# A change to a kernel

A Trainium2 kernel in raw Bass for eight cores. Each change is traced through the code before it is run; then its result is given, and at the end why.

## The inputs

From the reference program:

~~~python
kernel_name = 'mk_recurrent_d1_jaxref_2048_0c05b8'
def setup_inputs(seed: int = 0):
    np.random.seed(seed)
    _w = jnp.asarray
    def _L0_attn_setup():
        import jax, jax.numpy as jnp
        import numpy as np
        B, N, E = (4, 4096, 2048)
        H_DIM = 2048
        HEADS = 16
        DH = H_DIM // HEADS
        LN_EPS = 1e-05
        def _heads(t):
            b, n, _ = t.shape
            return t.reshape(b, n, HEADS, DH).transpose(0, 2, 1, 3)
        def _layernorm(x, g, b):
            mu = jnp.mean(x, axis=-1, keepdims=True)
            var = jnp.mean(jnp.square(x - mu), axis=-1, keepdims=True)
            return (x - mu) * jax.lax.rsqrt(var + LN_EPS) * g + b
        key = jax.random.key(seed)
        ks = jax.random.split(key, 10)
        s = 1.0 / np.sqrt(E)
        so = 1.0 / np.sqrt(H_DIM)
        return {'x': jax.random.normal(ks[0], (B, N, E), jnp.float32), 'Wqk': jax.random.normal(ks[1], (E, H_DIM), jnp.float32) * s, 'bqk': jnp.zeros((H_DIM,), jnp.float32), 'Wv': jax.random.normal(ks[2], (E, H_DIM), jnp.float32) * s, 'bv': jnp.zeros((H_DIM,), jnp.float32), 'Wu': jax.random.normal(ks[3], (E, H_DIM), jnp.float32) * s, 'bu': jnp.zeros((H_DIM,), jnp.float32), 'Wo': jax.random.normal(ks[4], (H_DIM, E), jnp.float32) * so, 'bo': jnp.zeros((E,), jnp.float32), 'ln_g': jnp.ones((H_DIM,), jnp.float32), 'ln_b': jnp.zeros((H_DIM,), jnp.float32)}
    _L0_attn_in = _L0_attn_setup()
    def _L0_ffn_setup():
        import jax, jax.numpy as jnp
        import numpy as np
        E = 8
        TOP_K = 2
        D = 2048
        F_E = 8192 // E
        EPS = 1e-06
        SCALE = E / TOP_K
        key = jax.random.key(seed)
        ks = jax.random.split(key, 6)
        B, S = (2, 2048)
        std = 0.02
        return {'hidden_states': jax.random.normal(ks[0], (B, S, D), jnp.float32), 'router_w': jax.random.normal(ks[1], (E, D), jnp.float32) * std, 'norm_w': jnp.ones((D,), jnp.float32), 'gate_w': jax.random.normal(ks[2], (E, D, F_E), jnp.float32) * std, 'up_w': jax.random.normal(ks[3], (E, D, F_E), jnp.float32) * std, 'down_w': jax.random.normal(ks[4], (E, F_E, D), jnp.float32) * std}
    _L0_ffn_in = _L0_ffn_setup()
    _d = {
        "L0_attn_x": _L0_attn_in["x"],
        "L0_attn_Wqk": _L0_attn_in["Wqk"],
        "L0_attn_bqk": _L0_attn_in["bqk"],
        "L0_attn_Wv": _L0_attn_in["Wv"],
        "L0_attn_bv": _L0_attn_in["bv"],
        "L0_attn_Wu": _L0_attn_in["Wu"],
        "L0_attn_bu": _L0_attn_in["bu"],
        "L0_attn_Wo": _L0_attn_in["Wo"],
        "L0_attn_bo": _L0_attn_in["bo"],
        "L0_attn_ln_g": _L0_attn_in["ln_g"],
        "L0_attn_ln_b": _L0_attn_in["ln_b"],
        "L0_ffn_router_w": _L0_ffn_in["router_w"],
        "L0_ffn_norm_w": _L0_ffn_in["norm_w"],
        "L0_ffn_gate_w": _L0_ffn_in["gate_w"],
        "L0_ffn_up_w": _L0_ffn_in["up_w"],
        "L0_ffn_down_w": _L0_ffn_in["down_w"],
    }
    _x0 = _d["L0_attn_x"]
    _d["L0_attn_x"] = jax.random.normal(jax.random.fold_in(jax.random.key(seed), 1), (8, 4096, 2048), dtype=_x0.dtype)
    del _x0
    return _d
~~~

## The kernel

This version passes the check below. Parts that the changes do not touch are left out, as marked.

~~~python
import numpy as np
import concourse.bass as bass
import concourse.mybir as mybir
from concourse.bass_utils import run_bass_kernel_spmd
F32 = mybir.dt.float32
BF16 = mybir.dt.bfloat16
I32 = mybir.dt.int32
AF = mybir.ActivationFunctionType
ALU = mybir.AluOpType
AX = mybir.AxisListType
NCORES = 8
D = 2048
SEQ = 4096
NT = SEQ // 128
KC = D // 128
# ... lines 16 to 18 left out
QVP = 8
NPASS = QVP + 4
NP = NT // 2
QVPAIRS = QVP * NP
PAIRS = NPASS * NP
BIG = 16
SMALL = 7
NTILE = BIG + SMALL
ORDER = sum([[2 * j, 2 * j + 1, BIG + j] for j in range(SMALL)], []) + [2 * SMALL, 2 * SMALL + 1]
NSUB = [4 if k < BIG else 2 for k in ORDER]
# ... lines 29 to 39 left out
XNT, W1, W0, XA, WK = 0, 131072, 147456, 163840, 188416
# ... lines 41 to 47 left out
YS = [(i, DN[i] + NSUB[i] * dc) for i in range(NTILE) for dc in range(4)]
WO_AT = sorted([(i, 8) for i in range(1, NTILE - 1) if NSUB[i] == 4] + [(1, 10), (4, 10)])
# ... lines 50 to 54 left out
def y_turn(group):
    count = [0] * 4
    for i, first in YS:
        s = (first // 2) % 4
        count[s] += 1
        if first <= group < first + NSUB[i]:
# ... lines 61 to 69 stand in the diff
        return nc.dram_tensor(name, shape, F32, kind="ExternalInput").ap()
    x_d = ext("x", [SEQ, D])
    wqk_d = ext("wqk", [D, D])
# ... lines 73 to 78 left out
    bo_d = ext("bo", [D])
    lng_d = ext("lng", [D])
    lnb_d = ext("lnb", [D])
    rw_d = ext("rw", [NE, D])
    nw_d = ext("nw", [D])
    gw_d = ext("gw", [NE, D, FE])
    uw_d = ext("uw", [NE, D, FE])
    dw_d = ext("dw", [NE, FE, D])
# ... lines 87 to 93 stand in the diff
    wall3 = wall.rearrange("(e p k) (c f) -> e k p c f", e=NE, p=128, k=CHUNKS, c=FC)
    def sb(name, shape, dtype):
        return nc.alloc_sbuf_tensor(name, shape, dtype).ap()
    def at(name, off, shape, dtype):
        return nc.alloc_sbuf_tensor_at(name, shape, dtype, offset=SB_END - REGION + off).ap()
    id_bf = sb("id_bf", [128, 128], BF16)
    id_f32 = sb("id_f32", [128, 128], F32)
    iot = sb("iot", [128, 128], F32)
    tri = sb("tri", [128, 128], BF16)
    ones_sq = sb("ones_sq", [128, 128], BF16)
    ones_f = sb("ones_f", [128, 32], F32)
    neg_half = sb("neg_half", [128, NT], F32)
    pos_half = sb("pos_half", [128, NT], F32)
    rwnT = sb("rwnT", [128, KC * 8], BF16)
# ... lines 108 to 111 left out
    rstd = sb("rstd", [128, 2], F32)
    lg_all = sb("lg_all", [128, NT * 8], F32)
    i_row = sb("i_row", [128, 128], F32)
    i_col = sb("i_col", [128, 1], F32)
    thr = sb("thr", [128, 16], F32)
    w8 = sb("w8", [128, 8], F32)
    i16 = sb("i16", [128, 16], F32)
    j8 = sb("j8", [128, 8], F32)
    pj8 = sb("pj8", [128, 8], F32)
    p12 = sb("p12", [128, 1], F32)
    cw = sb("cw", [128, 2 * NT], F32)
    slot_i = sb("slot_i", [128, 2 * NT], I32)
    widx = sb("widx", [128, NTILE], I32)
    tokidx = sb("tokidx", [128, TABC], I32)
# ... lines 126 to 133 stand in the diff
    nw8 = at("nw8", XNT + 4096 * 26, [8, D], F32)
    w_f32 = at("w_f32", XNT + 4096 * 8, [128, KC * 512], F32)
    x_sb = [at(f"x{i}", o, [128, D], F32)
            for i, o in enumerate((XA, XA + 8192, XNT + 4096 * 28, XNT + 4096 * 30))]
    xn_sb = [at(f"xn{i}", XA + 16384 + 4096 * i, [128, D], BF16) for i in range(2)]
    qvf = at("qvf", WK, [128, 1024], F32)
    el = at("el", WK + 4096, [128, 512], F32)
    q_bf = [at(f"q{i}", WK + 6144 + 1024 * i, [128, 512], BF16) for i in range(2)]
# ... lines 142 to 148 stand in the diff
    r_eq = rt_tile("r_eq", 1)
    r_m1 = rt_tile("r_m1", 2)
    r_m2 = rt_tile("r_m2", 3)
# ... lines 152 to 191 left out
    xgT = [at(f"xgT{i}", 49152 + 16384 * i, [128, KC * 512], BF16) for i in range(2)]
    wo_sb = at("wo", 81920, [128, KC * D], BF16)
    xg = at("xg", W0, [128, 4 * D], BF16)
    aT = [at(f"aT{i}", XA + 8192 * i, [128, FC * 512], BF16) for i in range(2)]
    sg = [at(f"sg{i}", XA + 16384 + 2048 * i, [128, 512], F32) for i in range(2)]
    yb = at("yb", WK, [128, 8 * 512], F32)
    x_t = [at(f"xt{i}", 8192 * i, [128, D], F32) for i in range(2)]
    y1 = [at("y1_0", 16384, [128, D], F32), at("y1_1", 24576, [128, D], F32), at("y1_2", WK, [128, D], F32)]
    y2 = [at("y2_0", 32768, [128, D], F32), at("y2_1", 40960, [128, D], F32)]
    m_sb = at("m", 49152, [128, D], F32)
# ... lines 202 to 211 stand in the diff
    def bank(i):
        return PS[:, 512 * i:512 * (i + 1)]
    def bank_bf(i):
        return PSB[:, 1024 * i:1024 * (i + 1)]
    kv_ps = bank(4)[:, 0:256]
    qt_ps = bank_bf(7)[:, 0:512]
    def lg_ps(t):
        o = 256 + 8 * (t % 2)
        return bank(7)[:, o:o + 8]
    sem = nc.alloc_semaphore
    def two(name):
        return [sem(f"{name}{i}") for i in range(2)]
    const_rdy, id_rdy, rwn_rdy, rwT_mm, rwT_rdy = (
        sem("const_rdy"), sem("id_rdy"), sem("rwn_rdy"), sem("rwT_mm"), sem("rwT_rdy"))
    rw_ld, wf_ld, wf_rdy = sem("rw_ld"), two("wf_ld"), sem("wf_rdy")
    x_ld = [sem(f"x_ld{i}") for i in range(4)]
    xn_st, w_ld, b_ld, conv = two("xn_st"), two("w_ld"), two("b_ld"), two("conv")
    st_rdy, mv_rdy, ve_rdy, rstd_rdy = sem("st_rdy"), sem("mv_rdy"), sem("ve_rdy"), sem("rstd_rdy")
    xn_rdy, xt_mm, xt_ev = sem("xn_rdy"), sem("xt_mm"), sem("xt_ev")
    mm_done, lg_mm, lg_ev = sem("mm_done"), sem("lg_mm"), sem("lg_ev")
# ... lines 232 to 238 stand in the diff
    xgt_mm, xgt_ev = sem("xgt_mm"), sem("xgt_ev")
# ... lines 240 to 256 stand in the diff
            slot, _, before = x_slot(t)
            if before >= 0:
                sp.wait_ge(xn_rdy, before + 1)
            sp.dma_start(out=x_sb[slot], in_=x_d[128 * t:128 * (t + 1), :]
                         ).then_inc(x_ld[slot], 16)
        def store_xn(t):
            sp.wait_ge(xn_rdy, t + 1)
            sp.dma_start(out=xn_s[128 * t:128 * (t + 1), :], in_=xn_sb[t % 2]
                         ).then_inc(xn_st[t % 2], 16)
        def load_bias(g):
            if g >= 2:
                sp.wait_ge(qv_ev, NP * (g - 1))
            b = bias[g % 2]
            if g < QVP:
                c = slice(256 * g, 256 * (g + 1))
                sp.dma_start(out=b[:, 0:256], in_=bqk_d[c].partition_broadcast(128)
                             ).then_inc(b_ld[g % 2], 16)
                sp.dma_start(out=b[:, 256:512], in_=bv_d[c].partition_broadcast(128)
                             ).then_inc(b_ld[g % 2], 16)
# ... lines 276 to 281 stand in the diff
            sp.wait_ge(qt_ev, P + 1)
            sp.dma_start(out=qt_s[2 * j:2 * j + 2, :, 256 * g:256 * (g + 1)].rearrange("t p n -> p t n"),
                         in_=qt_sb[P % 2].rearrange("p (t n) -> p t n", t=2)
                         ).then_inc(qt_st[P % 2], 16)
        def load_first_columns(h):
            w = w_f32.rearrange("p (c n) -> p c n", c=KC)[:, 8 * h:8 * (h + 1), :]
            for wd, o in ((wqk_d, 0), (wv_d, 256)):
                sp.dma_start(out=w[:, :, o:o + 256],
# ... lines 290 to 295 left out
        sp.dma_start(out=rw_sb, in_=rw_d).then_inc(rw_ld, 16)
        sp.dma_start(out=nw8, in_=nw_d.partition_broadcast(8)).then_inc(rw_ld, 16)
# ... lines 298 to 308 left out
        for P in range(QVPAIRS):
            g, j = divmod(P, NP)
# ... lines 311 to 318 left out
        for P in range(QVPAIRS, PAIRS):
            g, j = divmod(P, NP)
            if P == QVPAIRS:
# ... lines 322 to 332 stand in the diff
            sp.dma_start(out=qt_t[t % 2], in_=qt_s[t]).then_inc(qtt_ld[t % 2], 16)
# ... lines 334 to 340 stand in the diff
            sp.dma_start(out=x_t[t % 2], in_=x_d[128 * t:128 * (t + 1), :]
                         ).then_inc(xt_ld[t % 2], 16)
# ... lines 343 to 357 stand in the diff
                first_of_output()
            for dc in range(4):
                k = DN[i] + n * dc
                sp.wait_ge(y_ev, k + n)
                sp.dma_start(
                    out=y_s[SLOT0[i]:SLOT0[i] + 128 * n, 512 * dc:512 * (dc + 1)
                            ].rearrange("(j p) d -> p j d", p=128),
                    in_=yb[:, 512 * (k % 8):512 * (k % 8 + n)].rearrange("p (j d) -> p j d", j=n)
                ).then_inc(y_st[y_turn(k)[0]], 16)
        sp.wait_ge(dn_mm, DN[NTILE])
        load_qt(2)
# ... lines 369 to 385 stand in the diff
                gp.wait_ge(mm_done, NP * (g - 1))
            w = w_sb[g % 2].rearrange("p (c n) -> p c n", c=KC)
            if g < QVP:
# ... lines 389 to 392 left out
            else:
                k = g - QVP
# ... lines 395 to 397 left out
        def convert(i):
            e, k = divmod(i, CHUNKS)
# ... lines 400 to 409 left out
        def gather_x(i):
            n, c0 = NSUB[i], SLOT0[i] // 128
            if i == 0:
                gp.wait_ge(tok_rdy, 1)
                gp.wait_ge(mm_done, NP * (NPASS - 1))
                for k in range(2):
                    gp.wait_ge(xn_st[k], 16 * (NT // 2))
            else:
                gp.wait_ge(xgt_mm, XG[i])
            for j in range(n):
                gp.indirect_dma_start(
                    out=xg[:, D * j:D * (j + 1)], out_offset=None, in_=xn_s,
                    in_offset=bass.IndirectOffsetOnAxis(ap=tokidx[:, c0 + j:c0 + j + 1], axis=0)
                ).then_inc(xg_ld, 16)
        gp.memset(neg_half, -0.5)
# ... lines 425 to 431 stand in the diff
        gp.iota(w8, [[-1, 8]], base=8, channel_multiplier=0, allow_small_or_imprecise_dtypes=True)
        gp.iota(i16, [[1, 16]], channel_multiplier=0, allow_small_or_imprecise_dtypes=True)
        gp.iota(j8, [[1, 8]], channel_multiplier=0, allow_small_or_imprecise_dtypes=True)
        gp.iota(pj8, [[1, 4], [0, 2]], base=16, channel_multiplier=0,
                allow_small_or_imprecise_dtypes=True)
        gp.iota(p12, [[0, 1]], channel_multiplier=CHUNKS, allow_small_or_imprecise_dtypes=True)
        gp.iota(iot, [[1, 128]], channel_multiplier=-1, allow_small_or_imprecise_dtypes=True
                ).then_inc(const_rdy)
        def row_scale(t):
            gp.wait_ge(mv_rdy, t + 1)
            s = slice(t % 2, t % 2 + 1)
# ... lines 443 to 455 left out
        for P in range(NP, PAIRS - 8):
# ... lines 457 to 459 left out
            if P == QVPAIRS:
# ... lines 461 to 464 left out
                gp.tensor_tensor(r_rr, r_ra, r_rb, ALU.mult).then_inc(rr_step)
# ... lines 466 to 471 left out
        def gather_w(i, k):
            c = CHUNKS * i + k
            if c < RING:
                gp.wait_ge(mm_done, NP * (NPASS - 1) + c + 1)
# ... lines 476 to 487 left out
            gp.wait_ge(conv[i], 16 * (NPIECE // 2))
        for i in range(NTILE):
            for k in range(CHUNKS):
# ... lines 491 to 498 stand in the diff
                        gp.wait_ge(mm_done, PAIRS)
                    gp.dma_start(out=wo_sb[:, D * c:D * (c + 1)], in_=wo_d[128 * c:128 * (c + 1), :]
                                 ).then_inc(wo_ld, 16)
        def gather_y(t):
            if t >= 3:
                gp.wait_ge(t4_rdy, 4 * (t - 2))
            gp.indirect_dma_start(
                out=y1[t % 3], out_offset=None, in_=y_s,
                in_offset=bass.IndirectOffsetOnAxis(ap=slot_i[:, t:t + 1], axis=0)
            ).then_inc(y1_ld[t % 3], 16)
            if t >= 2:
                gp.wait_ge(yc_rdy, t - 1)
            gp.indirect_dma_start(
                out=y2[t % 2], out_offset=None, in_=y_s,
                in_offset=bass.IndirectOffsetOnAxis(ap=slot_i[:, NT + t:NT + t + 1], axis=0)
            ).then_inc(y2_ld[t % 2], 16)
        def row_scale3(t):
            gp.wait_ge(mv3_rdy, t + 1)
            s = slice(t % 2, t % 2 + 1)
            gp.tensor_scalar_add(ve3[:, s], mv3[:, 2 * (t % 2) + 1:2 * (t % 2) + 2], LN_EPS
# ... lines 519 to 543 stand in the diff
        ve.tensor_single_scalar(id_f32, iot, 0.0, ALU.is_equal)
        ve.tensor_single_scalar(tri, iot, 0.0, ALU.is_gt).then_inc(id_rdy)
        def row_stats(t):
# ... lines 547 to 555 left out
        def normalise(t):
            ve.wait_ge(rstd_rdy, t + 1)
            if t >= 2:
                ve.wait_ge(xt_mm, 2 * (t - 1))
                ve.wait_ge(xn_st[t % 2], 16 * (t // 2))
            ve.tensor_scalar(xn_sb[t % 2], x_sb[x_slot(t)[0]], mv_all[:, 2 * t:2 * t + 1],
                             rstd[:, t % 2:t % 2 + 1], ALU.subtract, ALU.mult).then_inc(xn_rdy)
        def evacuate(P):
            g, j = divmod(P, NP)
            b0 = 2 * (P % 2)
            ve.wait_ge(mm_done, P + 1)
            if j == 0:
                ve.wait_ge(b_ld[g % 2], b_target(g))
# ... lines 569 to 574 stand in the diff
                             ALU.add).then_inc(qv_ev)
        q_part = qvf.rearrange("p (i n) -> p i n", i=2)[:, :, 0:256]
        el3 = el.rearrange("p (i n) -> p i n", i=2)
        def q_transposed(P):
            g, j = divmod(P, NP)
            ve.wait_ge(kvt_mm, P + 1)
            if P >= 2:
                ve.wait_ge(qt_st[P % 2], 16 * (P // 2))
            ve.tensor_copy(qt_sb[P % 2], qt_ps).then_inc(qt_ev)
            if j == NP - 1:
                ve.tensor_copy(kv_bf[:, 256 * g:256 * (g + 1)], kv_ps).then_inc(kv_ev)
        def copy_logits(j):
            ve.wait_ge(lg_mm, j + 1)
            ve.tensor_copy(lg_all[:, 16 * j:16 * j + 16], bank(7)[:, 256:272]).then_inc(lg_ev)
# ... lines 589 to 594 left out
        def route(step):
            if step == 0:
                for i in range(2):
                    ve.wait_ge(xn_st[i], 16 * (NT // 2))
                var = mv_all.rearrange("p (t k) -> p t k", k=2)[:, :, 1]
                ve.tensor_single_scalar(r_a, var, LN_EPS, ALU.add).then_inc(rt)
                ve.tensor_scalar(r_b, var, 1.0 + RMS_EPS, LN_EPS * RMS_EPS, ALU.mult, ALU.add
                                 ).then_inc(rt)
            elif step == 1:
                ve.wait_ge(rr_step, 3)
                ve.wait_ge(lg_ev, NP)
# ... lines 606 to 612 left out
            elif step == 2:
# ... lines 614 to 618 left out
                ve.scalar_tensor_tensor(lg, r_m1, -1e30, lg, ALU.mult, ALU.add).then_inc(rt)
# ... lines 620 to 633 left out
            elif step == 4:
                ve.wait_ge(ex_done, 1)
                ve.tensor_single_scalar(r_mw, r_e, 1.0, ALU.add).then_inc(rt)
# ... lines 637 to 639 left out
                ve.tensor_single_scalar(cw[:, 0:NT], r_mw, MOE_SCALE, ALU.mult).then_inc(rt)
                ve.wait_ge(rt, 19)
                ve.tensor_mul(cw[:, NT:2 * NT], cw[:, 0:NT], r_e).then_inc(rt)
            elif step == 5:
                ve.wait_ge(rk_mm, 1)
                ve.tensor_copy(r_cs.rearrange("p (e t) -> p e t", e=8),
                               bank(6)[:, 0:256].rearrange("p (t e) -> p e t", e=8)).then_inc(rt)
# ... lines 647 to 654 left out
                ve.tensor_tensor(t_e(r_rank), t_e(bank(5)[:, 0:256]),
                                 r_cs.rearrange("p (e t) -> p t e", e=8), ALU.add).then_inc(rt)
            elif step == 6:
# ... lines 658 to 667 left out
                ve.scalar_tensor_tensor(r_sg, r_na, -2.0, r_c, ALU.mult, ALU.add).then_inc(rt)
                ve.tensor_tensor_scan(r_cA, ones_f[:, 0:8], r_na, 0.0, ALU.mult, ALU.add).then_inc(rt)
                ve.wait_ge(rt, 35)
                ve.tensor_tensor_scan(r_cS, ones_f[:, 0:8], r_sg, 0.0, ALU.mult, ALU.add).then_inc(rt)
                ve.wait_ge(rt, 37)
            elif step == 7:
                ve.tensor_sub(r_b1, r_cA, r_na).then_inc(rt)
                ve.tensor_scalar(r_ov[:, 0:1], r_cA[:, 7:8], -16.0, 0.0, ALU.add, ALU.max).then_inc(rt)
                ve.wait_ge(rt, 39)
                ve.tensor_single_scalar(r_ov[:, 0:1], r_ov[:, 0:1], 2.0, ALU.mult).then_inc(rt)
                ve.tensor_single_scalar(r_ov[:, 1:2], r_cA[:, 7:8], 2.0, ALU.mult).then_inc(rt)
                ve.tensor_single_scalar(r_b1, r_b1, 512.0, ALU.mult).then_inc(rt)
# ... lines 680 to 682 left out
                ve.tensor_single_scalar(r_a512, r_na, 512.0, ALU.mult).then_inc(rt)
                ve.wait_ge(rt, 44)
            elif step == 8:
                ve.tensor_single_scalar(r_g, r_si, float(SMALL), ALU.is_ge).then_inc(rt)
                ve.tensor_scalar(r_t, r_si, -1.0, -2.0 * BIG, ALU.mult, ALU.add).then_inc(rt)
                ve.wait_ge(rt, 46)
                ve.scalar_tensor_tensor(r_t, r_t, r_ov[:, 1:2], r_g, ALU.add, ALU.mult).then_inc(rt)
                ve.wait_ge(rt, 47)
                ve.scalar_tensor_tensor(r_t, r_t, 2.0 * BIG, r_si, ALU.add, ALU.add).then_inc(rt)
                ve.wait_ge(rt, 48)
                ve.scalar_tensor_tensor(r_db, r_t, 256.0, r_a512, ALU.mult, ALU.subtract).then_inc(rt)
# ... lines 694 to 696 left out
            elif step == 9:
# ... lines 698 to 700 left out
                ve.tensor_tensor(t_e(r_slot), t_e(r_rank), over_t(r_b1), ALU.add).then_inc(rt)
# ... lines 702 to 718 left out
            elif step == 11:
# ... lines 720 to 732 left out
                ve.tensor_scalar(r_cS, r_cS, r_ov[:, 0:1], None, ALU.add).then_inc(tile_rt)
# ... lines 734 to 749 left out
            elif step == 13:
# ... lines 751 to 753 left out
                ve.tensor_scalar(widx, r_ex[:, 0:NTILE], p12, None, ALU.add).then_inc(widx_rdy)
        def slot_rows(n):
# ... lines 756 to 759 left out
            for k in range(4):
# ... lines 761 to 764 left out
                ve.tensor_scalar(oh_hi[n % 2][:, o:o + TABC], i_row[:, 0:TABC], r_hif[:, c:c + 1],
                                 float(c % NT), ALU.is_equal, ALU.mult)
                i = ve.tensor_scalar(oh_hi[n % 2][:, o + TABC:o + 2 * TABC], i_row[:, 0:TABC],
                                     r_hif[:, c:c + 1], i_col, ALU.is_equal, ALU.mult)
            i.then_inc(oh_rdy)
        def slot_tokens():
            ve.wait_ge(tok_mm, NT // 2)
            ve.tensor_copy(r_tk, bank(4)[:, 0:2 * TABC]).then_inc(tile_rt)
# ... lines 773 to 778 stand in the diff
        normalise(1)
        row_stats(2)
# ... lines 781 to 787 left out
        for P in range(PAIRS):
            g, j = divmod(P, NP)
            if 1 <= P <= NP:
                copy_logits(P - 1)
            evacuate(P)
            if P == 0:
                ve.wait_ge(rwT_mm, 1)
                ve.tensor_copy(rwnT, bank(7)[:, 0:128]).then_inc(rwT_rdy)
            if g < QVP:
# ... lines 797 to 803 left out
                if P >= 2:
                    ve.wait_ge(kvt_mm, P - 1)
                ve.scalar_tensor_tensor(q_bf[P % 2].rearrange("p (i n) -> p i n", i=2), el3, -1.0,
                                        q_part, ALU.add, ALU.max).then_inc(q_rdy)
# ... lines 808 to 812 left out
            else:
                if P == QVPAIRS:
                    q_transposed(P - 1)
                if P < QVPAIRS + 14:
                    route(P - QVPAIRS)
                elif P < QVPAIRS + 14 + NT // 2:
# ... lines 819 to 824 stand in the diff
                ve.wait_ge(mv3_rdy, t)
            for q in range(4):
                i = ve.bn_stats(st3[:, 6 * q:6 * q + 6], bank(q))
# ... lines 828 to 869 stand in the diff
                ve.wait_ge(sg_rdy, FC * i + fc + 1)
                if fc == 0 and i >= 2:
                    ve.wait_ge(dn_mm, DN[i - 1])
                ve.tensor_mul(aT[i % 2][:, n * fc:n * (fc + 1)], sg[fc % 2][:, 0:n],
                              bank(2 + fc % 2)[:, 0:n]).then_inc(at_rdy)
            for dc in range(4):
# ... lines 876 to 881 stand in the diff
                    ve.tensor_copy(yb[:, 512 * (k % 8):512 * (k % 8 + 1)], bank(4 + k % 2)).then_inc(y_ev)
                    if i == NTILE - 1:
                        group = dc * NSUB[i] + j
# ... lines 885 to 925 stand in the diff
            se.activation(xnT[:, D * t + 1024 * h:D * t + 1024 * (h + 1)], bank_bf(5 + h), AF.Identity
                          ).then_inc(xt_ev)
        def copy_xg(i, k):
            j, h = divmod(k, 2)
            n = 128 * NSUB[i]
            se.wait_ge(xgt_mm, XG[i] + k + 1)
            if i >= 2 and k == 0:
                se.wait_ge(gu_mm, FC * (i - 1))
            dst = xgT[i % 2][:, 0:KC * n].rearrange("p (c n) -> p c n", c=KC)
            se.activation(dst[:, 8 * h:8 * (h + 1), 128 * j:128 * (j + 1)],
                          bank_bf(6 + h).rearrange("p (c n) -> p c n", c=8), AF.Identity
                          ).then_inc(xgt_ev)
        v_part = qvf.rearrange("p (i n) -> p i n", i=2)[:, :, 256:512]
        def cast_columns(k):
            if k % 2 == 0:
                se.wait_ge(wf_ld[k // 2], 32)
            s = slice(2048 * k, 2048 * (k + 1))
            se.activation(w_sb[0][:, s], w_f32[:, s], AF.Identity).then_inc(wf_rdy)
# ... lines 944 to 947 left out
        for P in range(PAIRS):
# ... lines 949 to 954 left out
            if g < QVP:
                se.wait_ge(el_rdy, P + 1)
                se.activation(el, el, AF.Exp).then_inc(exp_done)
                if P >= 2:
                    se.wait_ge(kvt_mm, P - 1)
                se.activation(v_bf[P % 2].rearrange("p (i n) -> p i n", i=2), v_part, AF.Silu
                              ).then_inc(v_rdy)
            else:
                if P == QVPAIRS + 4:
# ... lines 964 to 974 stand in the diff
                    copy_xg(0, P - (PAIRS - 8))
        for i in range(NTILE):
            n = 128 * NSUB[i]
            for fc in range(FC):
                f = FC * i + fc
                se.wait_ge(gu_mm, f + 1)
                if f >= 2:
                    se.wait_ge(at_rdy, f - 1)
                se.activation(sg[fc % 2][:, 0:n], bank(fc % 2)[:, 0:n], AF.Silu).then_inc(sg_rdy)
            if i + 1 < NTILE:
                for k in range(2 * NSUB[i + 1]):
                    copy_xg(i + 1, k)
        def scale_y(t):
            se.wait_ge(y1_ld[t % 3], 16 * (t // 3 + 1))
            se.activation(y1[t % 3], y1[t % 3], AF.Identity, scale=cw[:, t:t + 1]).then_inc(y1_rdy)
        def silu_y(t):
            se.wait_ge(yc_rdy, t + 1)
            se.activation(y1[t % 3], y1[t % 3], AF.Silu).then_inc(sgy_rdy)
        def copy_zt(t):
            for h in range(2):
                se.wait_ge(zt_mm, 2 * t + h + 1)
                if t >= 2:
# ... lines 997 to 1026 stand in the diff
            for c in range(KC):
                mm = pe.transpose(bank(7)[:, 8 * c:8 * (c + 1)], rw_sb[:, 128 * c:128 * (c + 1)],
                                  id_f32[0:8, 0:8])
# ... lines 1030 to 1058 left out
        def kv_and_qt(P):
            g, j = divmod(P, NP)
            pe.wait_ge(q_rdy, P + 1)
            pe.wait_ge(v_rdy, P + 1)
# ... lines 1063 to 1077 left out
            mm.then_inc(kvt_mm)
# ... lines 1079 to 1090 left out
        for P in range(PAIRS):
# ... lines 1092 to 1110 left out
            if P == QVPAIRS + 5:
                pe.wait_ge(rt, 16)
                pe.matmul(bank(5)[:, 0:256], tri, r_mask, start=True, stop=True)
                pe.matmul(bank(6)[:, 0:256], ones_sq, r_mask, start=True, stop=True).then_inc(rk_mm)
            if QVPAIRS + 15 <= P < QVPAIRS + 15 + NT // 2:
                n = P - QVPAIRS - 15
                pe.wait_ge(oh_rdy, n + 1)
                if n == 0:
                    pe.wait_ge(kv_ev, QVP)
# ... lines 1120 to 1128 left out
        def attend(t):
            if t == 0:
                pe.wait_ge(kv_ev, QVP)
            pe.wait_ge(qtt_ld[t % 2], 16 * (t // 2 + 1))
            if t >= 1:
                pe.wait_ge(m1_rdy, t)
            for h in range(16):
                s = slice(128 * h, 128 * (h + 1))
                mm = pe.matmul(PS[:, s], qt_t[t % 2][:, s], kv_bf[:, s], start=True, stop=True)
            mm.then_inc(att_mm)
        def transpose_z(t):
            pe.wait_ge(z_rdy, t + 1)
            for h in range(2):
                if t >= 1:
                    pe.wait_ge(zt_ev, 2 * t - 1 + h)
                for k in range(8):
                    c = 8 * h + k
                    mm = pe.transpose(bank_bf(6 + h)[:, 128 * k:128 * (k + 1)],
                                      z_bf[:, 128 * c:128 * (c + 1)], id_bf)
                mm.then_inc(zt_mm)
# ... lines 1149 to 1163 stand in the diff
        for i in range(NTILE):
            n = 128 * NSUB[i]
            pe.wait_ge(xgt_ev, XG[i + 1])
            for fc in range(FC):
# ... lines 1168 to 1175 left out
                for c in range(KC):
# ... lines 1177 to 1185 left out
            group = 0
            if i + 1 < NTILE:
                transpose_xg(i + 1, 0)
                transpose_xg(i + 1, 1)
                group = 2
# ... lines 1191 to 1193 left out
            for dc in range(4):
# ... lines 1195 to 1197 left out
                for j in range(NSUB[i]):
                    k = DN[i] + dc * NSUB[i] + j
                    if k >= 2:
                        pe.wait_ge(y_ev, k - 1)
                    for c in range(FC):
                        if k == DN[i]:
                            pe.wait_ge(at_rdy, FC * i + c + 1)
                        mm = pe.matmul(bank(4 + k % 2), aT[i % 2][:, n * c + 128 * j:n * c + 128 * (j + 1)],
                                       w[:, 512 * c:512 * (c + 1)], start=(c == 0), stop=(c == FC - 1))
                    mm.then_inc(dn_mm)
                    if i == NTILE - 1 and dc * NSUB[i] + j == 13:
                        transpose_z(0)
                    if i + 1 < NTILE and group < 2 * NSUB[i + 1]:
# ... lines 1211 to 1217 stand in the diff
                attend(t + 1)
            combine(t, 0)
            combine(t, 1)
# ... lines 1221 to 1224 left out
    tile_rt, widx_rdy = sem("tile_rt"), sem("widx_rdy")
# ... lines 1226 to 1258 left out
~~~

## The check

Each version is built for the chip and then run in the instruction-level simulator with its race detector on. The run must end, and the outputs must be finite and agree with the reference within bounds. A version can fail by a data race, a semaphore race, a deadlock, NaN or inf, wrong values, a read of memory that it has not written, or a refusal by the build. The simulator fills memory that was never written with NaN and refuses most reads of bytes that still belong to an earlier tile.

## Change 1, to the kernel above

~~~diff
--- before.py
+++ after.py
@@ -61,9 +61,11 @@
             return s, count[s]
 Y_STORED = [sum((first // 2) % 4 == s for _, first in YS) for s in range(4)]
 def w_target(g):
-    return b_target(g) - 32 * (g % 2 == 0)
+    if g < QVP:
+        return 32 * (g // 2 + g % 2)
+    return 32 * (QVP // 2 - 1 + g % 2) + 16 * ((g - QVP) // 2 + 1)
 def b_target(g):
-    return 32 * (g // 2 + 1) if g < QVP else 16 * QVP + 16 * ((g - QVP) // 2 + 1)
+    return 32 * (g // 2 + 1) if g < QVP else 16 * QVP + 48 * ((g - QVP) // 2 + 1)
 def build():
     nc = bass.Bass("TRN2", target_bir_lowering=False, dynamic_dma_scratch_size=8192)
     def ext(name, shape):
@@ -87,7 +89,8 @@
     out_d = nc.dram_tensor("out", [SEQ, D], F32, kind="ExternalOutput").ap()
     xn_s = nc.dram_tensor("xn_s", [SEQ, D], BF16, kind="Internal").ap()
     qt_s = nc.dram_tensor("qt_s", [NT, 128, D], BF16, kind="Internal").ap()
-    u_s = nc.dram_tensor("u_s", [NT, 128, D], BF16, kind="Internal").ap()
+    ug_s = nc.dram_tensor("ug_s", [NT, 128, D], BF16, kind="Internal").ap()
+    ub_s = nc.dram_tensor("ub_s", [NT, 128, D], BF16, kind="Internal").ap()
     y_s = nc.dram_tensor("y_s", [SLOTS, D], F32, kind="Internal").ap()
     wall = nc.dram_tensor("wall", [NE * 128 * CHUNKS, 4096], BF16, kind="Internal").ap()
     wall4 = wall.rearrange("(e p k) (c f) -> e k p c f", e=NE, p=128, k=CHUNKS, c=16)
@@ -126,8 +129,7 @@
     mv3 = sb("mv3", [128, 4], F32)
     ve3 = sb("ve3", [128, 2], F32)
     rs3 = sb("rs3", [128, 2], F32)
-    ones_row = sb("ones_row", [1, 128], BF16)
-    bo_r = sb("bo_r", [1, D], BF16)
+    gb1 = sb("gb1", [128, 1024], F32)
     xnT = at("xnT", XNT, [128, NT * D], BF16)
     w_sb = [at("w0", W0, [128, KC * 512], BF16), at("w1", W1, [128, KC * 512], BF16)]
     rw_sb = at("rw_sb", XNT + 4096 * 24, [8, D], F32)
@@ -142,7 +144,9 @@
     v_bf = [at(f"v{i}", WK + 8192 + 1024 * i, [128, 512], BF16) for i in range(2)]
     qt_sb = [at(f"qt{i}", WK + 10240 + 1024 * i, [128, 512], BF16) for i in range(2)]
     bias = [at(f"bias{i}", WK + 12288 + 2048 * i, [128, 512], F32) for i in range(2)]
-    u_bf = [at(f"u{i}", XA + 20480 + 2048 * i, [128, 1024], BF16) for i in range(2)]
+    ug_bf = [at(f"ug{i}", XA + 20480 + 2048 * i, [128, 1024], BF16) for i in range(2)]
+    ub_bf = [at(f"ub{i}", WK + 8192 + 2048 * i, [128, 1024], BF16) for i in range(2)]
+    gb = [gb1, at("gb0", WK + 4096, [128, 1024], F32)]
     def rt_tile(name, k, n=256):
         return at(name, XA + 1024 * k, [128, n], F32)
     lg = rt_tile("lg", 0)
@@ -202,10 +206,11 @@
     zT = [at(f"zT{i}", 57344 + 4096 * i, [128, D], BF16) for i in range(2)]
     qt_t = [at(f"qtt{i}", 65536 + 4096 * i, [128, D], BF16) for i in range(2)]
     z_bf = at("z", 73728, [128, D], BF16)
-    u_t = [at("ut0", 77824, [128, D], BF16), at("ut1", XA + 20480, [128, D], BF16)]
-    g_rep = at("g_rep", W0, [128, D], F32)
-    b_rep = at("b_rep", W0 + 8192, [128, D], F32)
-    o_t = [at(f"o{i}", XA + 8192 * i, [128, D], F32) for i in range(2)]
+    ug_t = [at("ugt0", 77824, [128, D], BF16), at("ugt1", XA + 20480, [128, D], BF16)]
+    ub_t = [at(f"ubt{i}", W0 + 8192 + 4096 * i, [128, D], BF16) for i in range(2)]
+    bo_rep = at("bo_rep", W0, [128, D], F32)
+    o_t = [at("o0", XA, [128, D], F32), at("o1", XA + 8192, [128, D], F32),
+           at("o2", WK + 8192, [128, D], F32)]
     st3 = at("st3", XA + 16384, [128, 24], F32)
     PS = nc.alloc_psum_tensor("PS", [128, 4096], F32).ap()
     PSB = PS.bitcast(BF16)
@@ -232,7 +237,7 @@
     qv_ev, el_rdy, exp_done, q_rdy, v_rdy = (
         sem("qv_ev"), sem("el_rdy"), sem("exp_done"), sem("q_rdy"), sem("v_rdy"))
     kvt_mm, kv_ev, qt_ev = sem("kvt_mm"), sem("kv_ev"), sem("qt_ev")
-    qt_st, u_st = two("qt_st"), two("u_st")
+    qt_st, u_st, ug_rdy = two("qt_st"), two("u_st"), sem("ug_rdy")
     rt, rr_step, rk_mm, ex_done = sem("rt"), sem("rr_step"), sem("rk_mm"), sem("ex_done")
     oh_rdy, tok_mm, tok_rdy = sem("oh_rdy"), sem("tok_mm"), sem("tok_rdy")
     xg_ld, r_ld = sem("xg_ld"), [sem(f"r_ld{i}") for i in range(RING)]
@@ -240,17 +245,16 @@
     gu_mm, sg_rdy, at_rdy, dn_mm, y_ev = (
         sem("gu_mm"), sem("sg_rdy"), sem("at_rdy"), sem("dn_mm"), sem("y_ev"))
     y_st, wo_ld = [sem(f"y_st{i}") for i in range(4)], sem("wo_ld")
-    bo_ld, rep_ld = sem("bo_ld"), sem("rep_ld")
-    qtt_ld, ut_ld, xt_ld, out_st = two("qtt_ld"), two("ut_ld"), two("xt_ld"), two("out_st")
+    bo_ld = sem("bo_ld")
+    qtt_ld, ut_ld, xt_ld = two("qtt_ld"), two("ut_ld"), two("xt_ld")
+    out_st = [sem(f"out_st{i}") for i in range(3)]
     y1_ld, y2_ld = [sem(f"y1_ld{i}") for i in range(3)], two("y2_ld")
-    s_kept = sem("s_kept")
+    s_ev = sem("s_ev")
     att_mm, st3_rdy, mv3_rdy, ve3_rdy, rs3_rdy = (
         sem("att_mm"), sem("st3_rdy"), sem("mv3_rdy"), sem("ve3_rdy"), sem("rs3_rdy"))
-    m1_rdy, m2_rdy, z_rdy, zt_mm, zt_ev = (
-        sem("m1_rdy"), sem("m2_rdy"), sem("z_rdy"), sem("zt_mm"), sem("zt_ev"))
+    m1_rdy, z_rdy, zt_mm, zt_ev = sem("m1_rdy"), sem("z_rdy"), sem("zt_mm"), sem("zt_ev")
     y1_rdy, yc_rdy, sgy_rdy, s_mm, t4_rdy, o_rdy = (
         sem("y1_rdy"), sem("yc_rdy"), sem("sgy_rdy"), sem("s_mm"), sem("t4_rdy"), sem("o_rdy"))
-    KEPT = 2
     ROUTED = 59
     def sync_program(sp):
         def load_x(t):
@@ -276,6 +280,15 @@
             else:
                 c = slice(512 * (g - QVP), 512 * (g - QVP + 1))
                 sp.dma_start(out=b, in_=bu_d[c].partition_broadcast(128)
+                             ).then_inc(b_ld[g % 2], 16)
+                if g == QVP + 1:
+                    sp.wait_ge(kvt_mm, QVPAIRS)
+                elif g >= QVP + 2:
+                    sp.wait_ge(ug_rdy, NP * (g - 1 - QVP))
+                w = gb[g % 2]
+                sp.dma_start(out=w[:, 0:512], in_=lng_d[c].partition_broadcast(128)
+                             ).then_inc(b_ld[g % 2], 16)
+                sp.dma_start(out=w[:, 512:1024], in_=lnb_d[c].partition_broadcast(128)
                              ).then_inc(b_ld[g % 2], 16)
         def store_qt(P):
             g, j = divmod(P, NP)
@@ -322,11 +335,12 @@
                 store_qt(P - 1)
             if j == 1 and g < NPASS - 1:
                 load_bias(g + 1)
-            sp.wait_ge(v_rdy, P + 1)
+            sp.wait_ge(ug_rdy, P - QVPAIRS + 1)
             c = 512 * (g - QVP)
-            sp.dma_start(out=u_s[2 * j:2 * j + 2, :, c:c + 512].rearrange("t p n -> p t n"),
-                         in_=u_bf[P % 2].rearrange("p (t n) -> p t n", t=2)
-                         ).then_inc(u_st[P % 2], 16)
+            for u_d, u in ((ug_s, ug_bf), (ub_s, ub_bf)):
+                sp.dma_start(out=u_d[2 * j:2 * j + 2, :, c:c + 512].rearrange("t p n -> p t n"),
+                             in_=u[P % 2].rearrange("p (t n) -> p t n", t=2)
+                             ).then_inc(u_st[P % 2], 16)
         def load_qt(t):
             if t >= 2:
                 sp.wait_ge(att_mm, t - 1)
@@ -334,7 +348,8 @@
         def load_u(t):
             if t >= 2:
                 sp.wait_ge(z_rdy, t - 1)
-            sp.dma_start(out=u_t[t % 2], in_=u_s[t]).then_inc(ut_ld[t % 2], 16)
+            sp.dma_start(out=ug_t[t % 2], in_=ug_s[t]).then_inc(ut_ld[t % 2], 16)
+            sp.dma_start(out=ub_t[t % 2], in_=ub_s[t]).then_inc(ut_ld[t % 2], 16)
         def load_xt(t):
             if t >= 2:
                 sp.wait_ge(o_rdy, 4 * (t - 1))
@@ -343,15 +358,14 @@
         def first_of_output():
             for i in range(2):
                 sp.wait_ge(qt_st[i], 16 * (QVPAIRS // 2))
-                sp.wait_ge(u_st[i], 16 * (4 * NP // 2))
+                sp.wait_ge(u_st[i], 32 * (4 * NP // 2))
             sp.wait_ge(gu_mm, FC * (NTILE - 1))
             sp.wait_ge(xgt_mm, XG[NTILE])
             load_qt(0)
             load_qt(1)
             load_u(0)
             load_u(1)
-            sp.dma_start(out=g_rep, in_=lng_d.partition_broadcast(128)).then_inc(rep_ld, 16)
-            sp.dma_start(out=b_rep, in_=lnb_d.partition_broadcast(128)).then_inc(rep_ld, 16)
+            sp.dma_start(out=bo_rep, in_=bo_d.partition_broadcast(128)).then_inc(bo_ld, 16)
         for i in range(NTILE):
             n = NSUB[i]
             if i == NTILE - 1:
@@ -369,17 +383,20 @@
         load_u(2)
         load_xt(0)
         load_xt(1)
+        load_qt(3)
+        load_u(3)
         for t in range(NT):
-            if t + 3 < NT:
-                load_qt(t + 3)
-                load_u(t + 3)
-            sp.wait_ge(o_rdy, 4 * (t + 1))
-            sp.dma_start(out=out_d[128 * t:128 * (t + 1), :], in_=o_t[t % 2]
-                         ).then_inc(out_st[t % 2], 16)
+            if t + 4 < NT:
+                load_qt(t + 4)
+                load_u(t + 4)
+            for c, quarters in ((slice(0, D), 4),) if t < NT - 1 else ((slice(0, 1536), 3), (slice(1536, D), 4)):
+                sp.wait_ge(o_rdy, 4 * t + quarters)
+                sp.dma_start(out=out_d[128 * t:128 * (t + 1), c], in_=o_t[t % 3][:, c]
+                             ).then_inc(out_st[t % 3], 16)
             if t + 2 < NT:
                 load_xt(t + 2)
-        for i in range(2):
-            sp.wait_ge(out_st[i], 16 * (NT // 2))
+        for i in range(3):
+            sp.wait_ge(out_st[i], 16 * (len(range(i, NT, 3)) + (i == (NT - 1) % 3)))
     def gpsimd_program(gp):
         def load_w(g):
             if g >= 2:
@@ -425,7 +442,6 @@
         gp.memset(pos_half, 0.5)
         gp.memset(ones_f, 1.0)
         gp.memset(ones_sq, 1.0)
-        gp.memset(ones_row, 1.0)
         gp.iota(i_row, [[1, 128]], channel_multiplier=0, allow_small_or_imprecise_dtypes=True)
         gp.iota(i_col, [[0, 1]], channel_multiplier=1, allow_small_or_imprecise_dtypes=True)
         gp.iota(thr, [[256, 16]], channel_multiplier=0, allow_small_or_imprecise_dtypes=True)
@@ -491,8 +507,6 @@
                 gather_w(i, k)
                 if k == 4 and i + 1 < NTILE:
                     gather_x(i + 1)
-                if k == 8 and i == NTILE - 2:
-                    gp.dma_start(out=bo_r, in_=bo_d.rearrange("(o d) -> o d", o=1)).then_inc(bo_ld, 16)
                 if (i, k) in WO_AT:
                     c = WO_AT.index((i, k))
                     if c == 0:
@@ -519,25 +533,34 @@
                                  ).then_inc(ve3_rdy)
             gp.wait_ge(ve3_rdy, t + 1)
             gp.tensor_tensor(rs3[:, s], ve3[:, s], neg_half[:, 0:1], ALU.pow).then_inc(rs3_rdy)
-        row_scale3(0)
-        row_scale3(1)
-        for s in range(4):
-            gp.wait_ge(y_st[s], 16 * Y_STORED[s])
-        gather_y(0)
-        gather_y(1)
-        for t in range(NT):
-            if t == 0:
-                row_scale3(2)
-            elif 2 <= t < NT - 1:
-                row_scale3(t + 1)
-            if t + 2 < NT:
-                gather_y(t + 2)
+        def add_x(t):
+            gp.wait_ge(xt_ld[t % 2], 16 * (t // 2 + 1))
+            if t < NT - 1:
+                gp.wait_ge(t4_rdy, 4 * (t + 1))
+                gp.tensor_add(o_t[t % 3], o_t[t % 3], x_t[t % 2]).then_inc(o_rdy, 4)
+                return
             for dc in range(4):
                 c = slice(512 * dc, 512 * (dc + 1))
                 gp.wait_ge(t4_rdy, 4 * t + dc + 1)
-                if dc == 0:
-                    gp.wait_ge(xt_ld[t % 2], 16 * (t // 2 + 1))
-                gp.tensor_add(o_t[t % 2][:, c], o_t[t % 2][:, c], x_t[t % 2][:, c]).then_inc(o_rdy)
+                gp.tensor_add(o_t[t % 3][:, c], o_t[t % 3][:, c], x_t[t % 2][:, c]).then_inc(o_rdy)
+        row_scale3(0)
+        for t in range(NT):
+            if t + 1 < NT:
+                row_scale3(t + 1)
+            if t == 0:
+                for s in range(4):
+                    gp.wait_ge(y_st[s], 16 * Y_STORED[s])
+                gather_y(0)
+            if t + 1 < NT:
+                gather_y(t + 1)
+            if t == 2:
+                add_x(0)
+            elif t == 3:
+                add_x(1)
+                add_x(2)
+            elif t >= 4:
+                add_x(t - 1)
+        add_x(NT - 1)
     def vector_program(ve):
         ve.wait_ge(const_rdy, 1)
         ve.tensor_single_scalar(id_bf, iot, 0.0, ALU.is_equal)
@@ -569,6 +592,8 @@
             if P >= 1:
                 ve.wait_ge(v_rdy, P)
                 ve.wait_ge(q_rdy, min(P, QVPAIRS))
+            if P > QVPAIRS:
+                ve.wait_ge(ug_rdy, P - QVPAIRS)
             ve.tensor_tensor(qvf.rearrange("p (i n) -> p i n", i=2),
                              PS[:, 512 * b0:512 * (b0 + 2)].rearrange("p (i n) -> p i n", i=2),
                              bias[g % 2].unsqueeze(1).to_broadcast([128, 2, 512]),
@@ -773,6 +798,23 @@
             ve.wait_ge(tile_rt, 14)
             ve.scalar_tensor_tensor(tokidx, r_tk[:, 0:TABC], 128.0, r_tk[:, TABC:2 * TABC],
                                     ALU.mult, ALU.add).then_inc(tok_rdy)
+        def scale_u(P):
+            g, j = divmod(P, NP)
+            ve.wait_ge(v_rdy, P + 1)
+            if P == QVPAIRS:
+                ve.wait_ge(xn_st[1], 16 * (NT // 2))
+                ve.wait_ge(kvt_mm, QVPAIRS)
+            elif P == QVPAIRS + 1:
+                for i in range(2):
+                    ve.wait_ge(qt_st[i], 16 * (QVPAIRS // 2))
+            else:
+                ve.wait_ge(u_st[P % 2], 32 * ((P - QVPAIRS) // 2))
+            u = qvf.rearrange("p (i n) -> p i n", i=2)
+            for out, c in ((ug_bf, 0), (ub_bf, 512)):
+                i = ve.tensor_tensor(out[P % 2].rearrange("p (i n) -> p i n", i=2), u,
+                                     gb[g % 2][:, c:c + 512].unsqueeze(1).to_broadcast([128, 2, 512]),
+                                     ALU.mult)
+            i.then_inc(ug_rdy)
         row_stats(0)
         normalise(0)
         row_stats(1)
@@ -819,6 +861,7 @@
                     slot_rows(P - QVPAIRS - 14)
                 elif P == QVPAIRS + 15 + NT // 2:
                     slot_tokens()
+                scale_u(P)
         def row_stats3(t):
             ve.wait_ge(att_mm, t + 1)
             if t >= 1:
@@ -828,42 +871,45 @@
             i.then_inc(st3_rdy)
             ve.wait_ge(st3_rdy, t + 1)
             ve.bn_aggr(mv3[:, 2 * (t % 2):2 * (t % 2) + 2], st3).then_inc(mv3_rdy)
-        def scale_g(t):
-            if t == 0:
-                ve.wait_ge(rep_ld, 32)
+        def norm_g(t):
             ve.wait_ge(mv3_rdy, t + 1)
+            ve.wait_ge(ut_ld[t % 2], 32 * (t // 2 + 1))
             if t >= 1:
                 ve.wait_ge(z_rdy, t)
-            ve.scalar_tensor_tensor(m_sb, PS[:, 0:2048], mv3[:, 2 * (t % 2):2 * (t % 2) + 1], g_rep,
+            ve.scalar_tensor_tensor(m_sb, PS[:, 0:2048], mv3[:, 2 * (t % 2):2 * (t % 2) + 1], ug_t[t % 2],
                                     ALU.subtract, ALU.mult).then_inc(m1_rdy)
-        def shift_b(t):
+        def norm_b(t):
             ve.wait_ge(m1_rdy, t + 1)
             ve.wait_ge(rs3_rdy, t + 1)
-            ve.scalar_tensor_tensor(m_sb, m_sb, rs3[:, t % 2:t % 2 + 1], b_rep, ALU.mult, ALU.add
-                                    ).then_inc(m2_rdy)
-        def gate_u(t):
-            ve.wait_ge(m2_rdy, t + 1)
-            ve.wait_ge(ut_ld[t % 2], 16 * (t // 2 + 1))
             if t >= 1:
                 ve.wait_ge(zt_mm, 2 * t)
-            ve.tensor_mul(z_bf, m_sb, u_t[t % 2]).then_inc(z_rdy)
+            ve.scalar_tensor_tensor(z_bf, m_sb, rs3[:, t % 2:t % 2 + 1], ub_t[t % 2], ALU.mult, ALU.add
+                                    ).then_inc(z_rdy)
         def add_y(t):
             ve.wait_ge(y1_rdy, t + 1)
             ve.wait_ge(y2_ld[t % 2], 16 * (t // 2 + 1))
             ve.scalar_tensor_tensor(y1[t % 3], y2[t % 2], cw[:, NT + t:NT + t + 1], y1[t % 3],
                                     ALU.mult, ALU.add).then_inc(yc_rdy)
-        def gate_s(t, dc):
+        def add_bo(t, dc):
             ve.wait_ge(s_mm, 4 * t + dc + 1)
-            if dc == 0:
-                ve.wait_ge(sgy_rdy, t + 1)
-                if t >= 2:
-                    ve.wait_ge(out_st[t % 2], 16 * (t // 2))
+            if t == 0 and dc == 0:
+                ve.wait_ge(bo_ld, 16)
+            if t == 2 and dc == 0:
+                for s in range(4):
+                    ve.wait_ge(y_st[s], 16 * Y_STORED[s])
+            if t >= 3 and dc == 0:
+                ve.wait_ge(out_st[t % 3], 16 * (t // 3))
             c = slice(512 * dc, 512 * (dc + 1))
-            ve.tensor_mul(o_t[t % 2][:, c], bank(4 + dc % 2), y1[t % 3][:, c]).then_inc(t4_rdy)
-        def gate_kept(t):
-            ve.wait_ge(s_kept, 4 * (t + 1))
+            ve.tensor_add(o_t[t % 3][:, c], bank(4 + dc % 2), bo_rep[:, c]).then_inc(s_ev)
+        def gate(t):
             ve.wait_ge(sgy_rdy, t + 1)
-            ve.tensor_mul(o_t[t], o_t[t], y1[t % 3]).then_inc(t4_rdy, 4)
+            ve.wait_ge(s_ev, 4 * (t + 1))
+            ve.tensor_mul(o_t[t % 3], o_t[t % 3], y1[t % 3]).then_inc(t4_rdy, 4)
+        def gate_quarter(t, dc):
+            ve.wait_ge(sgy_rdy, t + 1)
+            ve.wait_ge(s_ev, 4 * t + dc + 1)
+            c = slice(512 * dc, 512 * (dc + 1))
+            ve.tensor_mul(o_t[t % 3][:, c], o_t[t % 3][:, c], y1[t % 3][:, c]).then_inc(t4_rdy)
         for i in range(NTILE):
             n = 128 * NSUB[i]
             for fc in range(FC):
@@ -876,6 +922,9 @@
                 for j in range(NSUB[i]):
                     k = DN[i] + dc * NSUB[i] + j
                     ve.wait_ge(dn_mm, k + 1)
+                    if k == 0:
+                        for s in range(2):
+                            ve.wait_ge(u_st[s], 32 * (4 * NP // 2))
                     if k >= 8:
                         s, turns = y_turn(k - 8)
                         ve.wait_ge(y_st[s], 16 * turns)
@@ -885,41 +934,36 @@
                         if group == 1:
                             row_stats3(0)
                         elif group == 4:
-                            scale_g(0)
+                            norm_g(0)
                         elif group == 7:
-                            shift_b(0)
-                        elif group == 10:
-                            gate_u(0)
-        row_stats3(1)
-        scale_g(1)
-        shift_b(1)
-        gate_u(1)
-        row_stats3(2)
-        scale_g(2)
-        shift_b(2)
-        gate_u(2)
-        for t in range(KEPT):
-            add_y(t)
-            gate_kept(t)
-        for t in range(KEPT, NT):
-            if t + 1 < NT:
-                row_stats3(t + 1)
-                scale_g(t + 1)
-            if t == KEPT:
-                shift_b(t + 1)
-                gate_u(t + 1)
+                            norm_b(0)
+        for t in range(NT - 1):
+            row_stats3(t + 1)
+            norm_g(t + 1)
+            add_bo(t, 0)
+            norm_b(t + 1)
+            add_bo(t, 1)
+            if t == 1:
+                add_y(0)
+            elif t >= 2:
+                gate(t - 1 if t > 2 else 0)
+            add_bo(t, 2)
+            if t == 2:
+                gate(1)
+            if t >= 1:
                 add_y(t)
-            gate_s(t, 0)
-            if KEPT < t < NT - 1:
-                shift_b(t + 1)
-            gate_s(t, 1)
-            if KEPT < t < NT - 1:
-                gate_u(t + 1)
-                add_y(t + 1)
-            gate_s(t, 2)
-            gate_s(t, 3)
-            if t == KEPT:
-                add_y(t + 1)
+            add_bo(t, 3)
+        t = NT - 1
+        add_bo(t, 0)
+        add_y(t)
+        add_bo(t, 1)
+        gate(t - 1)
+        gate_quarter(t, 0)
+        gate_quarter(t, 1)
+        add_bo(t, 2)
+        gate_quarter(t, 2)
+        add_bo(t, 3)
+        gate_quarter(t, 3)
     def scalar_program(se):
         def copy_xt(t, h):
             se.wait_ge(xt_mm, 2 * t + h + 1)
@@ -964,11 +1008,7 @@
                     se.wait_ge(rt, 11)
                     se.activation(r_e, r_e, AF.Exp).then_inc(ex_done)
                 se.wait_ge(qv_ev, P + 1)
-                if P == QVPAIRS:
-                    se.wait_ge(xn_st[1], 16 * (NT // 2))
-                if P >= QVPAIRS + 2:
-                    se.wait_ge(u_st[P % 2], 16 * ((P - QVPAIRS) // 2))
-                se.activation(u_bf[P % 2], qvf, AF.Silu).then_inc(v_rdy)
+                se.activation(qvf, qvf, AF.Silu).then_inc(v_rdy)
                 if P >= PAIRS - 8:
                     if P == PAIRS - 8:
                         se.wait_ge(mm_done, PAIRS - 8)
@@ -997,30 +1037,18 @@
                     se.wait_ge(s_mm, 4 * (t - 1))
                 se.activation(zT[t % 2][:, 1024 * h:1024 * (h + 1)], bank_bf(6 + h), AF.Identity
                               ).then_inc(zt_ev)
-        def keep_s(t, dc):
-            se.wait_ge(s_mm, 4 * t + dc + 1)
-            se.activation(o_t[t][:, 512 * dc:512 * (dc + 1)], bank(4 + dc % 2), AF.Identity).then_inc(s_kept)
         copy_zt(0)
-        keep_s(0, 0)
-        keep_s(0, 1)
-        keep_s(0, 2)
         copy_zt(1)
-        keep_s(0, 3)
-        keep_s(1, 0)
         scale_y(0)
         scale_y(1)
-        keep_s(1, 1)
-        keep_s(1, 2)
         silu_y(0)
         copy_zt(2)
-        keep_s(1, 3)
         silu_y(1)
-        scale_y(2)
-        silu_y(2)
-        for t in range(KEPT, NT - 1):
-            scale_y(t + 1)
-            copy_zt(t + 1)
-            silu_y(t + 1)
+        for t in range(2, NT):
+            scale_y(t)
+            if t + 1 < NT:
+                copy_zt(t + 1)
+            silu_y(t)
     def tensor_program(pe):
         def transpose_router():
             pe.wait_ge(rwn_rdy, 1)
@@ -1149,15 +1177,12 @@
         def combine(t, dc):
             if dc == 0:
                 pe.wait_ge(zt_ev, 2 * t + 2)
-            if 2 <= 4 * t + dc < 4 * KEPT + 2:
-                pe.wait_ge(s_kept, 4 * t + dc - 1)
-            elif 4 * t + dc >= 2:
-                pe.wait_ge(t4_rdy, 4 * t + dc - 1)
+            if 4 * t + dc >= 2:
+                pe.wait_ge(s_ev, 4 * t + dc - 1)
             c0 = 512 * dc
-            pe.matmul(bank(4 + dc % 2), ones_row, bo_r[:, c0:c0 + 512], start=True, stop=False)
             for c in range(KC):
                 mm = pe.matmul(bank(4 + dc % 2), zT[t % 2][:, 128 * c:128 * (c + 1)],
-                               wo_sb[:, D * c + c0:D * c + c0 + 512], start=False, stop=(c == KC - 1))
+                               wo_sb[:, D * c + c0:D * c + c0 + 512], start=(c == 0), stop=(c == KC - 1))
             mm.then_inc(s_mm)
         pe.wait_ge(qv_ev, PAIRS)
         pe.wait_ge(tok_rdy, 1)
@@ -1211,7 +1236,6 @@
                         transpose_xg(i + 1, group)
                         group += 1
         pe.wait_ge(wo_ld, 16 * KC)
-        pe.wait_ge(bo_ld, 16)
         pe.wait_ge(y_ev, DN[NTILE])
         for t in range(NT):
             if t + 1 < NT:
~~~

### Trace

**Step 1, the hunks in order.**
- `w_target` is rewritten; `b_target` counts 48 per U pass.
- `u_s` splits into `ug_s` and `ub_s`.
- `ones_row` and `bo_r` go; `gb1` is new.
- `ug_bf` sits at XA+20480, `ub_bf` at WK+8192, `gb0` at WK+4096.
- The tail gets `ug_t`, `ub_t`, `bo_rep` and a third `o_t` at WK+8192.
- Semaphores: `ug_rdy`, `s_ev` and a third `out_st` come; `rep_ld`, `s_kept`, `m2_rdy` go.
- SP: LN loads in `load_bias`, two U stores per pair, doubled `load_u`, `bo_rep` load, prefetch of t+4, split last store, new final waits.
- GpSimd: `add_x`, new order of gathers and row scales.
- Vector: `scale_u`, `norm_g`, `norm_b`, `add_bo`, `gate`, `gate_quarter`, new tail order.
- Scalar: silu in place on `qvf`; `keep_s` gone.
- Tensor: the bias matmul goes; `combine` waits `s_ev`.

**Step 2, targets.** Old `w_target` for g<8 gives 32(g//2+1), less 32 when even, which is 32(g//2+g%2). For g=8 the old value is 128+16-32=112 and the new one 96+16=112; for g=9 both give 144. `b_ld[0]` reaches 128 after passes 0 to 6, and pass 8 adds bias plus two halves of `gb`: 176=128+48. The load of pass 10 first waits `qv_ev` 144, which follows Vector's wait for 176. Counts agree.

**Step 3, does loading `gb` overwrite live data?** `gb[0]` is `gb1`, private bytes. `gb[1]` covers WK+4096 to WK+8192, that is `el` and both `q_bf`. Pass 9's load waits `kvt_mm` 128; the tensor engine got there through `q_rdy`, so the reads of `el` and `q_bf` are over. Pass 10 reuses `gb1` after `ug_rdy` 16, exactly pass 8's pairs; pass 11 waits 32. Routing tiles declared in lines 152 to 191 are left out, so whether one lies in WK cannot be checked there.

**Step 4, `scale_u`.** P=128: `v_rdy` 129, `xn_st[1]` 256 and `kvt_mm` 128 precede writing `ug_bf[0]` (over `xn_sb[1]`) and `ub_bf[0]` (over `v_bf`). P=129 writes `ub_bf[1]`, over both `qt_sb`, after `qt_st` 1024 each; SP issues `store_qt(127)` at P=128 before its `ug_rdy` wait, and `q_transposed(127)` precedes `scale_u(128)`, so no cycle forms. P=130 waits `u_st[0]` 32, pair 128's two stores. P=191 waits 32*31=992 on `u_st[1]`, right again.

Can `evacuate(P)` overwrite `qvf` early? `ve.wait_ge(ug_rdy, P - QVPAIRS)` closes it. The in-place silu runs between `qv_ev` P+1 and `v_rdy` P+1. Its earlier waits in the iteration (such as `rt` 11 at P=132) depend on earlier route steps, and `copy_xg` follows the silu.

**Step 5, yb over `ub_bf`.** Tile 0 writes WK bytes from k=0. The added wait `u_st` 32*32=1024 covers all stores of both parities. `gb0` and `qvf` are read last by Vector itself, before it raises `at_rdy`, which the tensor engine waits for ahead of the `dn_mm` 1 that Vector's `k == 0` write waits for.

**Step 6, tail buffers.** `first_of_output` waits `xgt_mm` XG[23], so `xg` at W0 is dead. `bo_rep` takes W0 to W0+8192 and `ub_t` the rest up to XA, with no overrun. `ug_t[1]` lies over `ug_bf`, covered by `u_st` 1024. `z_bf` and `ug_t[0]` lie in `xgT[1]`, last used by tile 21 and closed by `gu_mm`. `o_t[2]` overlaps the second half of `yb`; `add_bo(2,0)` first waits every `y_st[s]` at `Y_STORED`. `o_t[0]` lies over `aT[0]`; `s_mm` 1 comes after all down matmuls on the in-order tensor engine.

**Step 7, arithmetic.** Reference: ((s-mu)*rstd*g+b)*u. The new form is (s-mu)*(g*u), then times rstd plus b*u. Equal, with bf16 rounding in `ug` and `ub`. Bias `bo` is now added in fp32 when the bank is evacuated, before the gate. `combine` starts with `start=(c == 0)`, so each bank begins a fresh group, as the Trainium skill's PSUM page requires of a group's first matmul. `add_bo` and `norm_g` have one PSUM input each, the limit that page gives.

**Step 8, banks 4 and 5.** Combine number k waits `s_ev` k-1, so the evacuation of k-2 is done. Vector issues `add_bo` strictly as 0, 1, ..., 127; banks agree. Attend t+1 waits `m1_rdy` t+1, after `norm_g(t)` read banks 0 to 3.

**Step 9, is there a cycle in the first tail trips?** Group 7 of the last tile runs `norm_b(0)`; transpose 0 follows at group 13. Vector t=0: stats 1, `norm_g(1)`, `add_bo(0,0)`, then `norm_b(1)` needs `rs3_rdy` 2, GpSimd's first loop action. GpSimd then gathers 0 and 1. Vector t=1: `norm_b(2)` needs row scale 3 of the count, issued at GpSimd t=1 before `gather_y(2)`, which waits `yc_rdy` 1 from `add_y(0)`. Scalar gives `y1_rdy` 1 after `copy_zt(1)`, and both scales precede `silu_y(0)`.

Vector t=2: `add_bo(2,0)` needs `copy_zt(2)`, behind `silu_y(0)` only. `gate(0)` raises `t4_rdy` to 4, releasing `gather_y(3)` and `add_x(0)`. Vector t=3: `add_bo(3,0)` waits `out_st[0]` 16; SP's store 0 sits behind `load_u(4)`, which waits `z_rdy` 3, reached at t=1. No cycle. `gate(2)` then releases `add_x(2)` at GpSimd t=3.

**Step 10, a middle trip, t=10.** `norm_b(11)` needs row scale 11, GpSimd t=10, behind `add_x(8)`, which needs `gate(8)` from Vector t=9 and x tile 8, loaded at SP t=6. `load_u(11)` is issued at SP t=7 after `z_rdy` 10, from Vector t=8. `add_bo(10,0)` waits `out_st[1]` 48, stores 1, 4, 7; store 7 needs `add_x(7)`. All are earlier.

**Step 11, reuse.** `y1` slot t%3 is gathered after `t4_rdy` 4(t-2), meaning `gate(t-3)`. `y2` waits `yc_rdy`. `m_sb` waits `z_rdy`; `z_bf` waits `zt_mm` 2t. `ub_t` and `ug_t` reload after `z_rdy`, which `norm_b` raises last. Each `ut_ld` value 32(t//2+1) is a full pair of loads; the Trainium skill's DMA page says only the full increment means landed data.

**Step 12, the end.** `gate(30)` brings `t4_rdy` to 124, then quarters to 128. `gate_quarter(31,1)` comes before `add_bo(31,2)` and needs `s_ev` only up to 126, beside `sgy_rdy` 32. The 1536-column store waits `o_rdy` 127, and GpSimd's last quarter touches other columns. Final `out_st`: 11, 11+1, 10 DMAs, as awaited.

**Step 13, space.** `gb1` adds 4096 bytes per partition; `bo_r` and `ones_row` free 4096 and 256. Growth is negative. Three semaphores come and three go.

**Step 14, forecast.** No fault follows from the printed lines. The riskiest new access is `ub_bf` over `v_bf` and `qt_sb`, closed by `kvt_mm` and the `qt_st` waits, with the unseen routing tiles left as residual risk. The version is expected to pass.

Verdict before the run: it passes the check (chance of passing: 85 in 100).

### Result

The version passed the check. It also gave the right result on a Trainium2 chip.

## Why change 1 passed

A near version failed with a data race:

~~~text
RaceCondition: Single-core race (core 0)
WRITE(yb_129) without proper synchronization with prior op READ(ub0_67) that updates u_st0 to 1024, but this WRITE only waited on u_st0 >= 992. The prior op is SDMA packets on HWDGE queue of SP (qSPDynamicHW) engines 0,1,2,3,4,5,6,7,8,9,10,11,12,13,14,15 (#351 on engine 0).
Prior Instruction I-770 :  SP DMACopy out=[dt.bfloat16@ub_s_set+7341568:[[2048, 128], [262144, 2], [1, 512]]] in=[dt.bfloat16@ub0_67_set:[[1024, 128], [512, 2], [1, 512]]] queue=qSPDynamicHW mode=Copy oob_is_err=True cce_op=AluOpType.bypass single_packet=False ant_dge_precooked=True  update:S[u_st0]+=16
[cut]
~~~

From that version to this one:

~~~diff
--- before.py
+++ after.py
@@ -923,4 +923,7 @@
                     k = DN[i] + dc * NSUB[i] + j
                     ve.wait_ge(dn_mm, k + 1)
+                    if k == 0:
+                        for s in range(2):
+                            ve.wait_ge(u_st[s], 32 * (4 * NP // 2))
                     if k >= 8:
                         s, turns = y_turn(k - 8)
~~~

The place easiest to break is the new home of `ub_bf`. It starts at `WK + 8192` with two buffers of 2048 bytes, while `yb` fills `WK` to `WK + 16384`. Group k=4 of tile 0 therefore lands on `ub_bf[0]` and k=5 on `ub_bf[1]`, whose last U stores are DMAs that may still be reading them.

Vector itself had waited too little. Its last waits in `scale_u` are for pairs 190 and 191, `32 * ((P - QVPAIRS) // 2)`, which is 992 for each parity. The last pair of stores on each `u_st` brings the count to 1024. The near version's message names this gap: the write to `yb_129` "only waited on u_st0 >= 992", against the read of `ub0_67` that brings `u_st0` to 1024.

The added lines at `k == 0` wait `u_st[s]` for 32*(4*16//2) = 1024 on both semaphores, so every U store has finished reading. The deciding rule comes from the message and from the DMA page: a DMA is over only when its full increment has arrived, and issuing it orders no later write by a compute engine.

Before the change, `u_bf` lay at `XA + 20480`, outside `yb`; no U buffer shared these bytes.

The trace in hindsight. Step 5 decided it: it took the `k == 0` wait, 32*32=1024, as covering all stores of both parities. That is the line whose absence failed the near version. Step 4's 992 for pair 191 also recounts, and pair 190 gives the message's 992 for `u_st0`. Steps 3 and 14 left one doubt, the unseen routing tiles in WK; the passing run found no race there. Step 4's placing of `store_qt(127)` is printed, but its `qt_st` count of 1024 rests partly on left-out lines, since the earlier `store_qt` calls are not shown. The chip run gave the right result, which the simulator alone would not have settled.

To carry over. When a buffer that DMAs read moves onto bytes a later phase rewrites, compare the last wait the writer already holds with the count after the final store, since a two-slot reuse wait stops one round short.
